# A change to a kernel

A Trainium2 kernel in raw Bass. Each change is traced through the code before it is run; then its result is given, and at the end why.

## The inputs

From the reference program:

~~~python
kernel_name = 'mk_early_fusion_d1_tok_img1024_r4_4797b3'
~~~

The reference program's inputs, by name, type and shape:

~~~text
x: float32 [16, 3, 96, 96]
txt: float32 [16, 128, 256]
L0_tok_W_lin: float32 [256, 768]
L0_tok_b_lin: float32 [256]
L0_tok_class_token: float32 [1, 1, 256]
L0_tok_position_embeddings: float32 [1, 37, 256]
L0_attn_Wq: float32 [256, 256]
L0_attn_Wk: float32 [256, 64]
L0_attn_Wv: float32 [256, 64]
L0_attn_Wo: float32 [256, 256]
L0_ffn_w1: float32 [1024, 256]
L0_ffn_conv_w: float32 [1024, 1, 3]
L0_ffn_conv_b: float32 [1024]
L0_ffn_w2: float32 [256, 1024]
~~~

## The kernel

This version passes the check below. Parts that the changes do not touch are left out, as marked.

~~~python
import numpy as np
from contextlib import ExitStack
import concourse.bass as bass
from concourse import mybir
F32 = mybir.dt.float32
BF16 = mybir.dt.bfloat16
F32R = mybir.dt.float32r
U16 = mybir.dt.uint16
ALU = mybir.AluOpType
ACT = mybir.ActivationFunctionType
AX = mybir.AxisListType
B = 16
CH, IMG, PATCH = 3, 96, 16
GRID = IMG // PATCH
NPATCH = GRID * GRID
TXT = 128
SEQ = 1 + NPATCH + TXT
D = 256
HQ, HKV, HD = 16, 4, 16
REP = HQ // HKV
HALF_WINDOW = 32
HID = 1024
LN_EPS = 1e-5
QMAX = 127.0
CLIP_MIN = 1e-5
PAIRS = B // 2
T = 2 * SEQ
NT = 3
TT = T // NT
KD = D // 128
MH = HID // 128
QB = 30
NB = T // QB
QP = REP * QB
KW = QB + 2 * HALF_WINDOW
SLOTS = 4
GROUPS = [range(g, min(g + SLOTS, NB)) for g in range(0, NB, SLOTS)]
VSTRIDE = 2 * HD
QK = HKV * HD
QGROUPS = REP + 1
KROWS = 2 * CH * PATCH
HALFP = PATCH // 2
NTOK = B * NPATCH
TOKT = -(-NTOK // 128)
LAST_TOK = NTOK - 128 * (TOKT - 1)
MAGIC = 12582912.0
NEG = -1e30
def key_start(j):
    return min(max(QB * j - HALF_WINDOW, 0), T - KW)
C_ID = 0
C_SEL = C_ID + 128
C_ROPE = C_SEL + HKV
C_KVM = C_ROPE + NT * 2 * HD
C_ONE = C_KVM + HKV
C_END = C_ONE + 128
STEP = 11
DEPTH = 5
EMBED, NORM1 = 0, 1
TURN_XN, PROJECT_QK, ROPE = 2, 3, 4
TURN_Q = (5, 6, 8, 9, 10, 10)
PROJECT_V = (11, 12)
V_SPLIT = 8
SCORES = 11
TURN_P, CONTEXT = SCORES + 1, SCORES + 2
CTX_END = [CONTEXT + js[-1] for js in GROUPS]
PICK = [t + 1 + (k == 0) for k, t in enumerate(CTX_END)]
TURN_INV = [t + 2 for t in PICK[:-1]] + [PICK[-1] + 1]
PROJECT_OUT = TURN_INV[-1] + 1
NORM2 = PROJECT_OUT + NT
TURN_XQ = NORM2 + 2
UP = TURN_XQ + 1
TURN_Y, SILU = UP + 2, UP + 3
SCALES2 = SILU + MH
DOWN = SCALES2 + 1
class Counts:
    def __init__(self, eng, n, loads=1):
        self.eng, self.n, self.per_load, self.known, self.older = eng, n, 16 * loads, {}, None
    def value(self, factor, less=0):
        if isinstance(self.n, int):
            return self.n * factor - less
        if (factor, less) not in self.known:
            if less:
                self.known[factor, less] = self.eng.snap(self.value(factor) - less)
            else:
                self.known[factor, less] = self.eng.snap(self.n * factor if factor > 1 else self.n)
        return self.known[factor, less]
    @property
    def pair(self):
        return self.value(1)
    @property
    def dma(self):
        return self.value(16)
    @property
    def loads(self):
        return self.value(self.per_load)
    def block(self, j):
        return self.value(NB, NB - 1 - j)
    def quarter(self, q):
        return self.value(MH // 2, MH // 2 - 1 - q)
    def tile(self, m):
        return self.value(MH, MH - 1 - m)
def in_flight(eng, pairs, loads=1):
    ages = [None if n is None else Counts(eng, n, loads) for n in pairs]
    for young, old in zip(ages, ages[1:]):
        if young is not None:
            young.older = old
    return ages
def due(ages, slot, start, count=1):
    times = [(n, slot + STEP * age - start) for age, n in enumerate(ages) if n is not None]
    return [(n, k) for n, k in times if 0 <= k < count]
def run_pairs(eng, step, loads=1, after_first=None):
    for n in range(1, DEPTH):
        step(in_flight(eng, range(n, 0, -1), loads))
        if n == 1 and after_first is not None:
            after_first()
    with eng.Fori(1, PAIRS - DEPTH + 2) as i:
        step(in_flight(eng, [i + DEPTH - 1 - k for k in range(DEPTH)], loads))
    for n in range(PAIRS + 1, PAIRS + DEPTH):
        step(in_flight(eng, [n - k if n - k <= PAIRS else None for k in range(DEPTH)], loads))
# ... lines 120 to 144 left out
def build(nc, x, txt, w_lin, b_lin, cls, pos, wq, wk, wv, wo, w1, conv_w, conv_b, w2, consts, maskbits, out):
    with ExitStack() as ctx:
        def sb(name, shape, dt=F32):
            return ctx.enter_context(nc.sbuf_tensor(name, shape, dt))
        def sem(name):
            return ctx.enter_context(nc.semaphore(name))
        def sems(name, n):
            return [sem(f"{name}{k}") for k in range(n)]
        tok_dram = nc.dram_tensor("tok_scratch", (NTOK, D), F32, kind="Internal").ap()
        cst = sb("cst", [128, C_END])
        ident = cst[:, C_ID:C_ID + 128]
# ... lines 156 to 172 left out
        base = sb("base", [TT, NT, D])
        def carve(region, offset, rows, shape, dt=F32):
            size = int(np.prod(shape))
            cols = size if dt == F32 else size // 2
            view = region[0:rows, offset:offset + cols]
            if dt != F32:
                view = view.bitcast(dt)
            names = "abcd"[:len(shape)]
            if len(shape) > 1:
                view = view.rearrange(f"p ({' '.join(names)}) -> p {' '.join(names)}", **dict(zip(names, shape)))
            return view, offset + cols
        early = sb("early", [128, 2 * MH * D + MH * D + 2 * CH * PATCH * PATCH + HALFP * D + TOKT * D])
        w1n, at = carve(early, 0, 128, [MH, D])
        w2n, at = carve(early, at, 128, [2, HID])
        w1q, at = carve(early, at, 128, [MH, D], BF16)
        w2q, at = carve(early, at, 128, [2, HID], BF16)
        wlin, at = carve(early, at, 128, [2, CH * PATCH * PATCH])
        wlT, at = carve(early, at, KROWS, [HALFP, D])
        tokp, at = carve(early, at, 128, [TOKT, D])
# ... lines 192 to 212 left out
        qsp = sb("qsp", [TT, NT, QGROUPS, 3, QK])
        q_hl = sb("q_hl", [128, T, REP])
        q_lh = sb("q_lh", [128, T, REP])
        kbd = sb("kbd", [128, HKV, T])
        vw = sb("vw", [KW, NB, HKV, VSTRIDE])
        mx = sb("mx", [QP, 4, HKV])
        sm, at = carve(early, 0, QP, [3, HKV * KW])
        pr, at = carve(early, at, QP, [3, HKV * KW])
        pT, at = carve(early, at, KW, [3, HKV * QP])
        ctxT, at = carve(early, at, 128, [T, REP])
        ctxn, at = carve(early, at, 128, [T, REP])
        rcp = sb("rcp", [QP, 2, SLOTS * HKV])
        rx = sb("rx", [QP, 2, SLOTS, HKV * VSTRIDE])
        h1 = sb("h1", [TT, NT, D])
        h1_old = sb("h1_old", [TT, NT, D])
# ... lines 228 to 239 left out
        u, at = carve(shared, 0, 128, [4, T])
        th, at = carve(shared, at, TT, [2, NT * 128])
        g, at = carve(shared, at, TT, [NT, HID])
        gr, at = carve(shared, at, TT, [HID])
        gq, at = carve(shared, at, TT, [NT, HID], BF16)
        osb, at = carve(shared, at, TT, [NT, D])
# ... lines 246 to 248 left out
        banks = [ctx.enter_context(nc.psum_tensor(f"bank{k}", [128, 512], F32)) for k in range(8)]
        S_BANK, PT_BANK, C_BANK, N_BANK, F_BANK, Z_BANK, YT_BANK, G_BANK = banks
        W_BANKS = [N_BANK, Z_BANK, YT_BANK, G_BANK]
        LAST_Q = 2 * NT - 1
        consts_in, first_tok_out, wts_in, w12_in, cls_in, tok_out = (sem(s) for s in (
            "consts_in", "first_tok_out", "wts_in", "w12_in", "cls_in", "tok_out"))
        img_in = sems("img_in", CH)
        zeroed = sem("zeroed")
        identb_made = sem("identb_made")
        wl_turned, wl_kept = sem("wl_turned"), sem("wl_kept")
        tok_summed, tok_kept = sem("tok_summed"), sem("tok_kept")
        w_absed, w_sumall, w_ternary, w_turned, w_kept = (sem(s) for s in (
            "w_absed", "w_sumall", "w_ternary", "w_turned", "w_kept"))
        setup_chain = sem("setup_chain")
        hin_loaded, embedded = sem("hin_loaded"), sem("embedded")
        h0_young_in, h0_in, h1_old_in = sem("h0_young_in"), sem("h0_in"), sem("h1_old_in")
        stats1, aggr1, var1, rstd1, xn_made = sem("stats1"), sem("aggr1"), sem("var1"), sem("rstd1"), sem("xn_made")
        mean_rstd1, neg_mean1 = sem("mean_rstd1"), sem("neg_mean1")
        xnT_turned, xnT_kept = sems("xnT_turned", KD), sems("xnT_kept", KD)
        qk_done, qk_kept, q_split = sems("qk_done", NT), sems("qk_kept", NT), sems("q_split", NT)
# ... lines 269 to 272 left out
        scored, maxed, shifted, exped, p_turned, pT_kept = (sem(s) for s in (
            "scored", "maxed", "shifted", "exped", "p_turned", "pT_kept"))
        NG = len(GROUPS)
# ... lines 276 to 290 left out
        LOADS_PER_PAIR = 6
        CLS_LOADS = 4 + HKV
        WEIGHT_LOADS = KD * REP + 5
# ... lines 294 to 300 left out
        def wait_apart(eng, semaphore, value):
            eng.wait_ge(zeroed, 1)
            eng.wait_ge(semaphore, value)
        def img_rows(c, half):
            r0 = 2 * c * PATCH + half
            return img[r0:r0 + 2 * PATCH - 1:2, :]
        block = ctx.enter_context(nc.Block())
        @block.sync
        def _(sp):
            sp.dma_start(wlin[:, :, :], w_lin.rearrange("(t p) f -> p t f", p=128)).then_inc(consts_in, 16)
            sp.dma_start(cst[:, :], consts).then_inc(consts_in, 16)
            sp.dma_start(blin[:, :], b_lin.unsqueeze(0).to_broadcast([128, D])).then_inc(consts_in, 16)
            xv = x.rearrange("b c (hp py) w -> c py b hp w", py=PATCH)
            for c in range(CH):
# ... lines 315 to 330 left out
            sp.sem_inc(stored, 16)
            def load(i):
                parts = [
                    (hin[txt0:TT, 0, :], txt_v[i, 0, 0:n00, :]),
                    (hin[0:first2, 1, :], txt_v[i, 0, n00:TXT, :]),
                    (hin[first2 + txt0:TT, 1, :], txt_v[i, 1, 0:n10, :]),
                    (hin[0:TT, 2, :], txt_v[i, 1, n10:TXT, :]),
                    (hin[1:txt0, 0, :], tok_v[i, 0, :, :]),
                    (hin[first2 + 1:first2 + txt0, 1, :], tok_v[i, 1, :, :]),
                ]
                for dst, src in parts:
                    sp.dma_start(dst, src).then_inc(hin_loaded, 16)
# ... lines 343 to 352 left out
            def step(ages, nxt):
                young, att, after_att, ffn, leaving = (list(ages) + [None] * DEPTH)[:DEPTH]
                if nxt is not None:
                    sp.wait_ge(embedded, young.pair)
                    load(nxt)
                if ffn is not None:
                    sp.wait_ge(h1_made[NT - 1], ffn.pair)
                    if leaving is not None:
                        sp.wait_ge(ffn_added[NT - 1], leaving.pair)
                    sp.dma_start(h1_old[:, :, :], h1[:, :, :]).then_inc(h1_old_in, 16)
                if leaving is not None:
                    sp.wait_ge(ffn_added[NT - 1], leaving.pair)
                    sp.dma_start(out_v[leaving.pair - 1], osb[:, :, :]).then_inc(stored, 16)
                if att is not None:
                    if after_att is not None:
                        sp.wait_ge(h1_made[NT - 1], after_att.pair)
                    sp.wait_ge(h0_young_in, att.dma)
                    sp.dma_start(h0[:, :, :], h0_young[:, :, :]).then_inc(h0_in, 16)
                if young is not None:
                    sp.wait_ge(embedded, young.pair)
                    if att is not None:
                        sp.wait_ge(h0_in, att.dma)
                    sp.dma_start(h0_young[:, :, :], emb[:, :, :]).then_inc(h0_young_in, 16)
# ... lines 376 to 383 left out
        def _(pool):
# ... lines 385 to 400 left out
            pool.dma_start(cw[:, :, :], conv_w.rearrange("(m p) o k -> p m (o k)", p=128)).then_inc(wts_in, 16)
            pool.dma_start(cb[:, :], conv_b.rearrange("(m p) -> p m", p=128), allow_slow_non_contiguous=True).then_inc(wts_in, 16)
            pool.dma_start(w1n[:, :, :], w1.rearrange("(m p) d -> p m d", p=128)).then_inc(w12_in, 16)
            pool.dma_start(w2n[:, :, :], w2.rearrange("(t p) h -> p t h", p=128)).then_inc(w12_in, 16)
            pool.wait_ge(cls_in, 16 * CLS_LOADS)
            def embed(n):
                pool.wait_ge(hin_loaded, n.loads)
                if n.older is not None:
                    pool.wait_ge(h0_young_in, n.older.dma)
                nc.gpsimd.tensor_tensor(emb[:, :, :], hin[:, :, :], base[:, :, :], ALU.add).then_inc(embedded, 1)
            def rstd(n, var, ve, rs, done):
                pool.wait_ge(var, n.pair)
                nc.gpsimd.tensor_tensor(rs[:, :], ve[:, :], half_neg[:, :], ALU.pow).then_inc(done, 1)
            def norm1(n):
                pool.wait_ge(rstd1, n.pair)
                nc.gpsimd.tensor_tensor(nm1[:, :], mv1[:, :, 0], rs1[:, :], ALU.mult).then_inc(mean_rstd1, 1)
                wait_apart(pool, mean_rstd1, n.pair)
                nc.gpsimd.tensor_scalar(nb1[:, :], nm1[:, :], -1.0, 1.0, ALU.mult, ALU.mult).then_inc(neg_mean1, 1)
                wait_apart(pool, neg_mean1, n.pair)
                for t in range(NT):
                    o = nc.gpsimd.tensor_scalar(xn[:, t, :], emb[:, t, :], rs1[:, t:t + 1], nb1[:, t:t + 1],
                                                ALU.mult, ALU.add)
                o.then_inc(xn_made, 1)
            def rope(n, t):
# ... lines 425 to 431 left out
                nc.gpsimd.tensor_tensor(rsn[:, :].rearrange("p (h d) -> p h d", h=heads), q_v,
                                        rope_tab[:, t, 1, :].unsqueeze(1).to_broadcast([TT, heads, HD]),
                                        ALU.mult).then_inc(rope_parts[t], 1)
                pool.wait_ge(rope_parts[t], n.pair)
                for e in range(2):
# ... lines 437 to 444 left out
                nc.gpsimd.tensor_tensor(qsp[:, t, :, 1, :].bitcast(F32R), q_v, qsp[:, t, :, 0, :],
                                        ALU.subtract).then_inc(q_split[t], 1)
            def quant_x(n):
                wait_apart(pool, scale1, n.pair)
                for t in range(NT):
                    o = nc.gpsimd.tensor_scalar(xr[:, t, :], xn2[:, t, :], am1[:, 2, t:t + 1], MAGIC,
                                                ALU.mult, ALU.add)
                o.then_inc(x_rounded, 1)
                wait_apart(pool, x_rounded, n.pair)
                nc.gpsimd.tensor_scalar(xq[:, :, :], xr[:, :, :], -MAGIC, 1.0, ALU.add, ALU.mult).then_inc(xq_made, 1)
            def quant_g(n, t):
                wait_apart(pool, scale2, n.pair)
                if t:
                    pool.wait_ge(gq_made[t - 1], n.pair)
                nc.gpsimd.tensor_scalar(gr, g[:, t, :], am2[:, 2, t:t + 1], MAGIC,
                                        ALU.mult, ALU.add).then_inc(g_rounded[t], 1)
                wait_apart(pool, g_rounded[t], n.pair)
                nc.gpsimd.tensor_scalar(gq[:, t, :], gr, -MAGIC, 1.0,
                                        ALU.add, ALU.mult).then_inc(gq_made[t], 1)
            def spread_inv(n, k):
                cnt = len(GROUPS[k])
                pool.wait_ge(sums_inv[k], n.pair)
                nc.gpsimd.tensor_tensor(
                    rx[:, k % 2, 0:cnt, :].rearrange("p j (k v) -> p (j k) v", k=HKV),
                    rcp[:, k % 2, 0:cnt * HKV].unsqueeze(2).to_broadcast([QP, cnt * HKV, VSTRIDE]),
                    ones[0:QP, 0:1].unsqueeze(2).to_broadcast([QP, cnt * HKV, VSTRIDE]),
                    ALU.mult).then_inc(inv_spread[k], 1)
            def step(ages):
                for n in ages[3:]:
                    if n is not None:
                        pool.wait_ge(h1_made[0], n.pair)
                for s in range(STEP):
                    for n, _ in due(ages, s, EMBED):
                        embed(n)
                        rstd(n, var1, ve1, rs1, rstd1)
                    for n, _ in due(ages, s, NORM1):
                        norm1(n)
                    for n, _ in due(ages, s, NORM2 + 1):
                        quant_x(n)
                    for n, _ in due(ages, s, NORM2):
                        rstd(n, var2, ve2, rs2, rstd2)
                    for k in range(NG):
                        for n, _ in due(ages, s, PICK[k]):
                            spread_inv(n, k)
                    for n, t in due(ages, s, SCALES2, NT):
                        quant_g(n, t)
                    for n, t in due(ages, s, ROPE, NT):
                        rope(n, t)
            run_pairs(pool, step, LOADS_PER_PAIR)
        @block.scalar
        def _(act):
# ... lines 496 to 502 left out
            def keep_xnT(n, k):
                act.wait_ge(xnT_turned[k], n.pair)
                nc.scalar.copy(xnT[:, k, :], F_BANK[:, 0:T]).then_inc(xnT_kept[k], 1)
            def keep_qk(n, t):
                act.wait_ge(qk_done[t], n.pair)
                nc.scalar.copy(qk[:, t, :], F_BANK[0:TT, 0:QGROUPS * QK]).then_inc(qk_kept[t], 1)
            def keep_v(n, part):
                j0, j1 = ((0, V_SPLIT), (V_SPLIT, NB))[part]
                act.wait_ge(v_done[part], n.pair)
                nc.scalar.copy(vw[:, j0:j1, :, 0:HD],
                               F_BANK[0:KW, 0:(j1 - j0) * QK].rearrange("p (j k h) -> p j k h", k=HKV, h=HD)
                               ).then_inc(v_kept[part], 1)
            def keep_q(n, load):
                t, dst = load // 2, (q_hl, q_lh)[load % 2]
                act.wait_ge(qT_turned[load], n.pair)
                nc.scalar.copy(dst[:, t * TT:(t + 1) * TT, :].bitcast(F32R),
                               (S_BANK if load == LAST_Q else F_BANK)[:, 0:REP * TT].rearrange("p (r c) -> p c r", r=REP)
                               ).then_inc(qT_kept[load], 1)
            def keep_k(n):
                act.wait_ge(kT_turned, n.pair)
                for kv in range(HKV):
                    o = nc.scalar.activation(kbd[:, kv, :].bitcast(F32R), F_BANK[:, 0:T], ACT.Copy,
                                             scale=kvmask[:, kv:kv + 1])
                o.then_inc(kbd_kept, 1)
            def keep_mid(n):
                act.wait_ge(sT_done, n.pair)
                nc.scalar.copy(sT[:, :], YT_BANK[:, 0:T]).then_inc(sT_kept, 1)
                act.wait_ge(xqT_turned, n.pair)
                nc.scalar.copy(xqT[:, :, :],
                               Z_BANK[:, :].bitcast(BF16)[:, 0:KD * T].rearrange("p (k c) -> p k c", k=KD)
                               ).then_inc(xqT_kept, 1)
            def mid(n, m):
                act.wait_ge(dequanted, n.tile(m))
                nc.scalar.activation(u[:, m % 4, :].rearrange("p (b s) -> p b s", b=2), hp[:, m % 4, :, 1:SEQ + 1],
                                     ACT.Identity, bias=cb[:, m:m + 1], scale=cw[:, m, 1:2]).then_inc(mid_tap, 1)
            def tanh(n, m):
                act.wait_ge(y_turned, n.tile(m))
                if m >= 2:
                    act.wait_ge(silued, n.tile(m - 2))
                nc.scalar.activation(th[:, m % 2, :], YT_BANK[0:TT, 0:NT * 128], ACT.Tanh,
                                     scale=0.5).then_inc(tanhed, 1)
            def exp(n, j):
                act.wait_ge(shifted, n.block(j))
                if j >= 3:
                    act.wait_ge(p_turned, n.block(j - 3))
                nc.scalar.activation(pr[:, j % 3, :], sm[:, j % 3, :], ACT.Exp,
                                     scale=HD ** -0.5).then_inc(exped, 1)
            def keep_pT(n, j):
                act.wait_ge(p_turned, n.block(j))
                nc.scalar.copy(pT[:, j % 3, :], PT_BANK[0:KW, 0:HKV * QP]).then_inc(pT_kept, 1)
            def keep_ctx(n, k):
                js = GROUPS[k]
                act.wait_ge(ctx_done[k], n.pair)
                nc.scalar.copy(ctxT[:, js[0] * QB:(js[-1] + 1) * QB, :],
                               C_BANK[:, 0:len(js) * QP].rearrange("p (q r) -> p q r", r=REP)).then_inc(ctx_kept[k], 1)
            def keep_gqT(n, t):
                act.wait_ge(gqT_turned[t], n.pair)
                if t == 2:
                    act.wait_ge(down_done[0], n.pair)
                nc.scalar.copy(gqT[:, t % 2, :], G_BANK[:, :].bitcast(BF16)[:, 0:MH * TT]).then_inc(gqT_kept[t], 1)
            def keep_ternary():
                for s in range(4):
                    act.wait_ge(w_turned, s + 1)
                    src = W_BANKS[s][:, :].bitcast(BF16)
                    if s < 2:
                        dst = w1T[:, s, :]
                    else:
                        t = s - 2
                        dst = w2T[:, :, t * 128:(t + 1) * 128]
                        src = src.rearrange("p (m d) -> p m d", m=MH)
                    nc.scalar.copy(dst, src).then_inc(w_kept, 1)
            def step(ages):
                for s in range(STEP):
                    for n, j in due(ages, s, SCORES + 1, NB):
                        exp(n, j)
                    for n, m in due(ages, s, TURN_Y, MH):
                        tanh(n, m)
                    for n, t in due(ages, s, PROJECT_QK, 2):
                        keep_qk(n, 2 * t)
                    for n, _ in due(ages, s, TURN_XN):
                        keep_xnT(n, 0)
                    for load in range(2 * NT):
                        for n, _ in due(ages, s, TURN_Q[load]):
                            keep_q(n, load)
                    for n, _ in due(ages, s, TURN_Q[LAST_Q]):
                        keep_k(n)
                    for n, m in due(ages, s, UP, MH):
                        mid(n, m)
                    for n, j in due(ages, s, TURN_P, NB):
                        keep_pT(n, j)
                    for n, _ in due(ages, s, TURN_XN):
                        keep_xnT(n, 1)
                    for n, _ in due(ages, s, PROJECT_QK):
                        keep_qk(n, 1)
                    for n, t in due(ages, s, DOWN, NT):
                        keep_gqT(n, t)
                    for k in range(NG):
                        for n, _ in due(ages, s, CTX_END[k]):
                            keep_ctx(n, k)
                    for part in range(2):
                        for n, _ in due(ages, s, PROJECT_V[part]):
                            keep_v(n, part)
                    for n, _ in due(ages, s, TURN_XQ):
                        keep_mid(n)
            run_pairs(act, step, after_first=keep_ternary)
        @block.vector
        def _(dve):
            link_count = [0]
            def link(o):
                link_count[0] += 1
                o.then_inc(setup_chain, 1)
                dve.wait_ge(setup_chain, link_count[0])
            dve.wait_ge(consts_in, 16 * 3)
            nc.vector.tensor_copy(identb[:, :], ident).then_inc(identb_made, 1)
            for s in range(TOKT):
                rows = 128 if s < TOKT - 1 else LAST_TOK
                dve.wait_ge(tok_summed, s + 1)
                nc.vector.tensor_tensor(tokp[0:rows, s, :], banks[s % 4][0:rows, 0:D], blin[0:rows, :],
                                        ALU.add).then_inc(tok_kept, 1)
            dve.wait_ge(zeroed, 3)
            def ternary_weights():
                dve.wait_ge(w12_in, 32)
                nc.vector.tensor_reduce(wabs[:, 0:1], w1n[:, :, :], axis=AX.XY, op=ALU.add, apply_absolute_value=True)
                nc.vector.tensor_reduce(wabs[:, 1:2], w2n[:, :, :], axis=AX.XY, op=ALU.add,
                                        apply_absolute_value=True).then_inc(w_absed, 1)
                dve.wait_ge(w_sumall, 1)
                link(nc.vector.tensor_scalar(wstat[:, 0:2], banks[7][:, 0:2], 1.0 / (HID * D), CLIP_MIN,
# ... lines 630 to 637 left out
            def stats_of(n, h, st, mv, ve, stats, aggr, var):
                for t in range(NT):
                    o = nc.vector.bn_stats(st[:, t, :], h[:, t, :])
                o.then_inc(stats, 1)
                wait_apart(dve, stats, n.pair)
                for t in range(NT):
                    o = nc.vector.bn_aggr(mv[:, t, :], st[:, t, :])
                o.then_inc(aggr, 1)
                dve.wait_ge(aggr, n.pair)
                nc.vector.tensor_scalar(ve[:, :], mv[:, :, 1], LN_EPS, None, ALU.add).then_inc(var, 1)
            def norm2(n):
                dve.wait_ge(rstd2, n.pair)
                for t in range(NT):
                    o = nc.vector.tensor_scalar(xn2[:, t, :], h1[:, t, :], mv2[:, t, 0:1], rs2[:, t:t + 1],
                                                ALU.subtract, ALU.mult)
                o.then_inc(xn2_made, 1)
                dve.wait_ge(xn2_made, n.pair)
                nc.vector.tensor_reduce(am1[:, 0, :], xn2[:, :, :], axis=AX.X, op=ALU.max,
                                        apply_absolute_value=True).then_inc(max1, 1)
            def scales1(n):
                dve.wait_ge(max1, n.pair)
                nc.vector.tensor_scalar(am1[:, 1, :], am1[:, 0, :], CLIP_MIN, None, ALU.max).then_inc(clip1, 1)
                dve.wait_ge(clip1, n.pair)
                nc.vector.reciprocal(am1[:, 3, :], am1[:, 1, :]).then_inc(inv1, 1)
                dve.wait_ge(inv1, n.pair)
                nc.vector.tensor_scalar(am1[:, 2, :], am1[:, 3, :], QMAX, None, ALU.mult).then_inc(scale1, 1)
                for t in range(NT):
                    o = nc.vector.tensor_scalar(diag[:, t * TT:(t + 1) * TT], ident[0:TT, 0:TT], am1[:, 1, t:t + 1],
                                                w1s[0:TT, 0:1], ALU.mult, ALU.mult)
                o.then_inc(diag_made, 1)
            def dequant(n, m):
                dve.wait_ge(up_done, n.tile(m))
                if m == 0:
                    dve.wait_ge(sT_kept, n.pair)
                nc.vector.tensor_tensor(hp[:, m % 4, :, 1:SEQ + 1],
                                        Z_BANK[:, 0:T].rearrange("p (b s) -> p b s", b=2),
                                        sT[:, :].rearrange("p (b s) -> p b s", b=2), ALU.mult).then_inc(dequanted, 1)
            def tap(n, m, side, after, done):
                dve.wait_ge(after, n.tile(m))
                u_v = u[:, m % 4, :].rearrange("p (b s) -> p b s", b=2)
                nc.vector.scalar_tensor_tensor(out=u_v, in0=hp[:, m % 4, :, side:side + SEQ],
                                               scalar=cw[:, m, side:side + 1], in1=u_v,
                                               op0=ALU.mult, op1=ALU.add).then_inc(done, 1)
            def silu(n, m):
                dve.wait_ge(tanhed, n.tile(m))
                if m == 0 and n.older is not None:
                    dve.wait_ge(g_rounded[NT - 1], n.older.pair)
                nc.vector.scalar_tensor_tensor(out=g[:, :, m * 128:(m + 1) * 128],
                                               in0=th[:, m % 2, :].rearrange("p (t c) -> p t c", t=NT), scalar=1.0,
                                               in1=YT_BANK[0:TT, 0:NT * 128].rearrange("p (t c) -> p t c", t=NT),
                                               op0=ALU.add, op1=ALU.mult).then_inc(silued, 1)
            def two_tiles_max(n, q):
                dve.wait_ge(silued, n.tile(2 * q + 1))
                nc.vector.tensor_reduce(gmax[:, q, :], g[:, :, 256 * q:256 * (q + 1)], axis=AX.X, op=ALU.max,
                                        apply_absolute_value=True).then_inc(two_maxed, 1)
            def scales2(n):
                dve.wait_ge(two_maxed, n.quarter(MH // 2 - 1))
# ... lines 695 to 699 left out
                nc.vector.reciprocal(am2[:, 3, :], am2[:, 1, :]).then_inc(inv2, 1)
                dve.wait_ge(inv2, n.pair)
                nc.vector.tensor_scalar(am2[:, 2, :], am2[:, 3, :], QMAX, None, ALU.mult).then_inc(scale2, 1)
                nc.vector.tensor_scalar(am2[:, 4, :], am2[:, 1, :], w2s[0:TT, 0:1], None, ALU.mult).then_inc(undo2, 1)
            def row_max(n, j):
                dve.wait_ge(scored, n.block(j))
                nc.vector.tensor_reduce(mx[:, j % 4, :],
                                        S_BANK[0:QP, 0:HKV * KW].rearrange("p (k c) -> p k c", k=HKV),
                                        axis=AX.X, op=ALU.max).then_inc(maxed, 1)
            def shift(n, j):
                dve.wait_ge(maxed, n.block(j))
                if j >= 3:
                    dve.wait_ge(exped, n.block(j - 3))
                nc.vector.tensor_tensor(sm[:, j % 3, :].rearrange("p (k c) -> p k c", k=HKV),
                                        S_BANK[0:QP, 0:HKV * KW].rearrange("p (k c) -> p k c", k=HKV),
                                        mx[:, j % 4, :].unsqueeze(2).to_broadcast([QP, HKV, KW]),
                                        ALU.subtract).then_inc(shifted, 1)
            def invert_sums(n, k):
                cnt = len(GROUPS[k]) * HKV
                dve.wait_ge(sums_picked[k], n.pair)
                nc.vector.reciprocal(rcp[:, k % 2, 0:cnt], N_BANK[0:QP, 0:cnt]).then_inc(sums_inv[k], 1)
            def norm_ctx(n, k):
                js = GROUPS[k]
                span = slice(js[0] * QB, (js[-1] + 1) * QB)
                dve.wait_ge(inv_turned[k], n.pair)
                nc.vector.tensor_tensor(ctxn[:, span, :], ctxT[:, span, :],
                                        N_BANK[:, 0:len(js) * QP].rearrange("p (c r) -> p c r", r=REP),
                                        ALU.mult).then_inc(ctx_normed[k], 1)
            def stats1_of(n):
                dve.wait_ge(embedded, n.pair)
                stats_of(n, emb, st1, mv1, ve1, stats1, aggr1, var1)
            def stats2_of(n):
                for t in range(NT):
                    dve.wait_ge(h1_made[t], n.pair)
                stats_of(n, h1, st2, mv2, ve2, stats2, aggr2, var2)
            def add_att(n, t):
                dve.wait_ge(wo_done[t], n.pair)
                if t == 0:
                    dve.wait_ge(h0_in, n.dma)
                    if n.older is not None:
                        dve.wait_ge(h1_old_in, n.older.dma)
                nc.vector.tensor_tensor(h1[:, t, :], N_BANK[0:TT, 0:D], h0[:, t, :],
                                        ALU.add).then_inc(h1_made[t], 1)
            def add_ffn(n, t):
                dve.wait_ge(down_done[t], n.pair)
                if t == 0:
                    dve.wait_ge(undo2, n.pair)
                    dve.wait_ge(h1_old_in, n.dma)
                    dve.wait_ge(stored, n.dma)
                o = nc.vector.scalar_tensor_tensor(out=osb[:, t, :], in0=G_BANK[0:TT, 0:D], scalar=am2[:, 4, t:t + 1],
                                                   in1=h1_old[:, t, :], op0=ALU.mult, op1=ALU.add)
                o.then_inc(ffn_added[t], 1)
            def step(ages):
                for s in range(STEP):
                    for n, m in due(ages, s, SILU, MH):
                        silu(n, m)
                    for n, _ in due(ages, s, NORM2):
                        stats2_of(n)
                    for n, m in due(ages, s, UP + 1, MH):
                        tap(n, m, 0, mid_tap, left_tap)
                    for n, j in due(ages, s, SCORES, NB):
                        row_max(n, j)
                    for n, m in due(ages, s, UP, MH):
                        dequant(n, m)
                    for n, j in due(ages, s, SCORES, NB):
                        shift(n, j)
                    for n, _ in due(ages, s, EMBED):
                        stats1_of(n)
                    for k in range(NG):
                        for n, _ in due(ages, s, PICK[k]):
                            invert_sums(n, k)
                    for n, _ in due(ages, s, NORM2 + 1):
                        scales1(n)
                    for n, m in due(ages, s, SILU, MH):
                        if m % 2:
                            two_tiles_max(n, m // 2)
                    for n, _ in due(ages, s, NORM2):
                        norm2(n)
                    for n, m in due(ages, s, UP + 1, MH):
                        tap(n, m, 2, left_tap, conv_done)
                    for n, t in due(ages, s, DOWN + 1, NT):
                        add_ffn(n, t)
                    for n, t in due(ages, s, PROJECT_OUT, NT):
                        add_att(n, t)
                    for k in range(NG):
                        for n, _ in due(ages, s, TURN_INV[k]):
                            norm_ctx(n, k)
                    for n, _ in due(ages, s, SCALES2 - 1):
                        scales2(n)
                    if s == EMBED and len(ages) == 1:
                        ternary_weights()
            run_pairs(dve, step)
        @block.tensor
        def _(pe):
# ... lines 794 to 802 left out
            for s in range(TOKT):
# ... lines 804 to 806 left out
                for px in range(HALFP):
                    at = HALFP + px + s * 128 * PATCH
                    o = nc.tensor.matmul(banks[s % 4][0:rows, 0:D],
                                         img[:, at:at + PATCH * (rows - 1) + 1:PATCH],
                                         wlT[:, px, :], start=(px == 0), stop=(px == HALFP - 1))
                o.then_inc(tok_summed, 1)
            pe.wait_ge(tok_kept, TOKT)
            pe.wait_ge(wts_in, 16 * WEIGHT_LOADS)
            pe.wait_ge(cls_in, 16 * CLS_LOADS)
            pe.wait_ge(zeroed, 3)
            def sum_weights():
                pe.wait_ge(w_absed, 1)
                nc.tensor.matmul(banks[7][:, 0:2], ones, wabs[:, :], start=True, stop=True).then_inc(w_sumall, 1)
            def turn_ternary():
                pe.wait_ge(identb_made, 1)
                for s in range(4):
                    pe.wait_ge(w_ternary, 1 if s < 2 else 2)
                    dst = W_BANKS[s][:, :].bitcast(BF16)
                    for m in range(MH):
                        src = w1q[:, m, s * 128:(s + 1) * 128] if s < 2 else w2q[:, s - 2, m * 128:(m + 1) * 128]
                        o = nc.tensor.transpose(dst[:, m * 128:(m + 1) * 128], src, identb[:, :])
                    o.then_inc(w_turned, 1)
                pe.wait_ge(w_kept, 4)
            def turn_xn(n, k):
                if k == 0:
                    pe.wait_ge(xn_made, n.pair)
                    if n.older is not None:
                        pe.wait_ge(v_kept[1], n.older.pair)
                else:
                    pe.wait_ge(xnT_kept[k - 1], n.pair)
                for t in range(NT):
                    o = nc.tensor.transpose(F_BANK[:, t * TT:(t + 1) * TT],
                                            xn[:, t, k * 128:(k + 1) * 128], ident[0:TT, 0:TT])
                o.then_inc(xnT_turned[k], 1)
            def project_qk(n, t):
                pe.wait_ge(xnT_kept[KD - 1] if t == 0 else qk_kept[t - 1], n.pair)
                for k in range(KD):
                    o = nc.tensor.matmul(F_BANK[0:TT, 0:QGROUPS * QK], xnT[:, k, t * TT:(t + 1) * TT],
                                         wqk[:, k, :], start=(k == 0), stop=(k == KD - 1))
                o.then_inc(qk_done[t], 1)
            def project_v(n, part):
                j0, j1 = ((0, V_SPLIT), (V_SPLIT, NB))[part]
                pe.wait_ge(v_kept[0] if part else kbd_kept, n.pair)
                for j in range(j0, j1):
                    k0 = key_start(j)
                    for k in range(KD):
                        o = nc.tensor.matmul(F_BANK[0:KW, (j - j0) * QK:(j - j0 + 1) * QK],
                                             xnT[:, k, k0:k0 + KW], wv_sb[:, k, :],
                                             start=(k == 0), stop=(k == KD - 1))
                o.then_inc(v_done[part], 1)
            def turn_q(n, load):
                t, part = load // 2, load % 2
                if part == 0:
                    pe.wait_ge(q_split[t], n.pair)
                if load == LAST_Q:
                    if n.older is not None:
                        pe.wait_ge(shifted, n.older.block(NB - 1))
                else:
                    pe.wait_ge(qT_kept[load - 1] if load else qk_kept[NT - 1], n.pair)
                for r in range(REP):
                    o = nc.tensor.transpose((S_BANK if load == LAST_Q else F_BANK)[:, r * TT:(r + 1) * TT],
                                            qsp[:, t, r, part:part + 2, :].rearrange("p a c -> p (a c)"),
                                            ident[0:TT, 0:TT])
                o.then_inc(qT_turned[load], 1)
            def turn_k(n):
                pe.wait_ge(qT_kept[LAST_Q - 1], n.pair)
                for t in range(NT):
                    o = nc.tensor.transpose(F_BANK[:, t * TT:(t + 1) * TT],
                                            qsp[:, t, REP, 0:2, :].rearrange("p a c -> p (a c)"), ident[0:TT, 0:TT])
                o.then_inc(kT_turned, 1)
            def spread_scale(n):
                pe.wait_ge(diag_made, n.pair)
                if n.older is not None:
                    pe.wait_ge(silued, n.older.tile(MH - 1))
                nc.tensor.matmul(YT_BANK[:, 0:T], ones[0:TT, :], diag[:, :], start=True, stop=True).then_inc(sT_done, 1)
            def turn_xq(n):
                pe.wait_ge(xq_made, n.pair)
                dst = Z_BANK[:, :].bitcast(BF16)
                for k in range(KD):
                    for t in range(NT):
                        o = nc.tensor.transpose(dst[:, k * T + t * TT:k * T + (t + 1) * TT],
                                                xq[:, t, k * 128:(k + 1) * 128], identb[0:TT, 0:TT])
                o.then_inc(xqT_turned, 1)
            def up(n, m):
                if m == 0:
                    pe.wait_ge(xqT_kept, n.pair)
                else:
                    pe.wait_ge(dequanted, n.tile(m - 1))
                for k in range(KD):
                    o = nc.tensor.matmul(Z_BANK[:, 0:T], w1T[:, k, m * 128:(m + 1) * 128], xqT[:, k, :],
                                         start=(k == 0), stop=(k == KD - 1))
                o.then_inc(up_done, 1)
            def turn_y(n, m):
                pe.wait_ge(conv_done, n.tile(m))
                if m == 0:
                    pe.wait_ge(sT_kept, n.pair)
                else:
                    pe.wait_ge(silued, n.tile(m - 1))
                for t in range(NT):
                    o = nc.tensor.transpose(YT_BANK[0:TT, t * 128:(t + 1) * 128],
                                            u[:, m % 4, t * TT:(t + 1) * TT], ident)
                o.then_inc(y_turned, 1)
            def scores(n, j):
                if j == 0:
                    pe.wait_ge(kbd_kept, n.pair)
                else:
                    pe.wait_ge(shifted, n.block(j - 1))
                k0 = key_start(j)
                dst = S_BANK[0:QP, 0:HKV * KW]
                nc.tensor.matmul(dst, identb[0:QP, 0:QP], mask_v[:, j, :].unsqueeze(1).to_broadcast([QP, HKV, KW]),
                                 start=True, stop=False)
                keys = kbd[:, :, k0:k0 + KW].bitcast(F32R)
                nc.tensor.matmul(dst, q_hl[:, j * QB:(j + 1) * QB, :].bitcast(F32R), keys, start=False, stop=False)
                nc.tensor.matmul(dst, q_lh[:, j * QB:(j + 1) * QB, :].bitcast(F32R), keys,
                                 start=False, stop=True).then_inc(scored, 1)
            def turn_p(n, j):
                pe.wait_ge(exped, n.block(j))
                if j:
                    pe.wait_ge(pT_kept, n.block(j - 1))
                for kv in range(HKV):
                    o = nc.tensor.transpose(PT_BANK[0:KW, kv * QP:(kv + 1) * QP],
                                            pr[:, j % 3, kv * KW:(kv + 1) * KW], ident[0:QP, 0:QP])
                o.then_inc(p_turned, 1)
            def context(n, j):
                k = j // SLOTS
                pe.wait_ge(pT_kept, n.block(j))
                if j == 0:
                    pe.wait_ge(v_kept[0], n.pair)
# ... lines 935 to 944 left out
            def pick_row_sums(n, k):
                pe.wait_ge(ctx_kept[k], n.pair)
                if k:
                    pe.wait_ge(ctx_normed[k - 1], n.pair)
                elif n.older is not None:
                    pe.wait_ge(h1_made[NT - 1], n.older.pair)
                for c, j in enumerate(GROUPS[k]):
                    o = nc.tensor.matmul(N_BANK[0:QP, c * HKV:(c + 1) * HKV], ctxT[:, j * QB:(j + 1) * QB, :],
                                         pick_sums, start=True, stop=True)
                o.then_inc(sums_picked[k], 1)
            def turn_inv(n, k):
                pe.wait_ge(inv_spread[k], n.pair)
                for c in range(len(GROUPS[k])):
                    o = nc.tensor.transpose(N_BANK[:, c * QP:(c + 1) * QP], rx[:, k % 2, c, :], ident[0:QP, 0:QP])
                o.then_inc(inv_turned[k], 1)
            def project_out(n, t):
                pe.wait_ge(ctx_normed[NG - 1] if t == 0 else h1_made[t - 1], n.pair)
                for r in range(REP):
                    o = nc.tensor.matmul(N_BANK[0:TT, 0:D], ctxn[:, t * TT:(t + 1) * TT, r], wo_sb[:, r, :],
                                         start=(r == 0), stop=(r == REP - 1))
                o.then_inc(wo_done[t], 1)
            def turn_gq(n, t):
                pe.wait_ge(gq_made[t], n.pair)
                if t:
                    pe.wait_ge(ffn_added[t - 1], n.pair)
                dst = G_BANK[:, :].bitcast(BF16)
                for m in range(MH):
                    o = nc.tensor.transpose(dst[:, m * TT:(m + 1) * TT], gq[:, t, m * 128:(m + 1) * 128],
                                            identb[0:TT, 0:TT])
                o.then_inc(gqT_turned[t], 1)
            def down(n, t):
                pe.wait_ge(gqT_kept[t], n.pair)
                for m in range(MH):
                    o = nc.tensor.matmul(G_BANK[0:TT, 0:D], gqT[:, t % 2, m * TT:(m + 1) * TT], w2T[:, m, :],
                                         start=(m == 0), stop=(m == MH - 1))
                o.then_inc(down_done[t], 1)
            def step(ages):
                for s in range(STEP):
                    for n, j in due(ages, s, SCORES, NB):
                        scores(n, j)
                    for n, m in due(ages, s, UP, MH):
                        up(n, m)
                    for n, _ in due(ages, s, TURN_XN):
                        turn_xn(n, 0)
                    for n, t in due(ages, s, PROJECT_QK, 2):
                        project_qk(n, 2 * t)
                    for load in range(2 * NT):
                        for n, _ in due(ages, s, TURN_Q[load]):
                            turn_q(n, load)
                    for n, _ in due(ages, s, TURN_Q[LAST_Q]):
                        turn_k(n)
                    for n, t in due(ages, s, DOWN + 1, NT):
                        down(n, t)
                    for n, m in due(ages, s, TURN_Y, MH):
                        turn_y(n, m)
                    for n, t in due(ages, s, PROJECT_OUT, NT):
                        project_out(n, t)
                    for k in range(NG):
                        for n, _ in due(ages, s, TURN_INV[k]):
                            turn_inv(n, k)
                        for n, _ in due(ages, s, PICK[k]):
                            pick_row_sums(n, k)
                    for n, j in due(ages, s, TURN_P, NB):
                        turn_p(n, j)
                    for n, _ in due(ages, s, PROJECT_QK):
                        project_qk(n, 1)
                    for n, j in due(ages, s, CONTEXT, NB):
                        context(n, j)
                    if s == TURN_XN and len(ages) == 1:
                        sum_weights()
                    for n, _ in due(ages, s, TURN_XN):
                        turn_xn(n, 1)
                    for n, t in due(ages, s, DOWN, NT):
                        turn_gq(n, t)
                    for part in range(2):
                        for n, _ in due(ages, s, PROJECT_V[part]):
                            project_v(n, part)
                    for n, _ in due(ages, s, TURN_XQ):
                        spread_scale(n)
                        turn_xq(n)
            run_pairs(pe, step, after_first=turn_ternary)
_INS = ['x', 'txt', 'L0_tok_W_lin', 'L0_tok_b_lin', 'L0_tok_class_token', 'L0_tok_position_embeddings',
        'L0_attn_Wq', 'L0_attn_Wk', 'L0_attn_Wv', 'L0_attn_Wo', 'L0_ffn_w1', 'L0_ffn_conv_w', 'L0_ffn_conv_b',
        'L0_ffn_w2']
def kernel(**inputs):
# ... lines 1030 to 1036 left out
    for name, a in [(n, inputs[n]) for n in _INS] + [("consts", table), ("masks", masks)]:
        a = _np.ascontiguousarray(a)
        arrays[f"in_{name}"] = a
        args.append(nc.dram_tensor(f"in_{name}", a.shape, _mybir.dt.from_np(a.dtype), kind="ExternalInput").ap())
    out = nc.dram_tensor("out", (B, SEQ, D), F32, kind="ExternalOutput").ap()
# ... lines 1042 to 1045 left out
~~~

## The check

Each version is built for the chip and then run in the instruction-level simulator with its race detector on. The run must end, and the outputs must be finite and agree with the reference within bounds. A version can fail by a data race, a semaphore race, a deadlock, NaN or inf, wrong values, a read of memory that it has not written, or a refusal by the build. The simulator fills memory that was never written with NaN and refuses most reads of bytes that still belong to an earlier tile. The race detector takes semaphore waits and drains, with what follows from them, as order. Queue order serves between TensorE's matmuls and transposes, except in the row-tile case below; on another engine it does not order a compute instruction's write after an earlier compute instruction's read, whatever the distance. It also counts as data races, when nothing orders them, two engines on one PSUM bank and 32-partition quadrant, reads included; two matmuls from different row tiles of one tiling mode into one bank and quadrant; and two Pool instructions in which different Q7 cores both read or both write the same 16 partitions, the cores being counted from each operand's start partition. A wait on an engine's compute instruction covers its earlier compute instructions. Most reads of SBUF or PSUM bytes last written under another tensor's name are refused, padding included.

## Change 1, to the kernel above

~~~diff
--- before.py
+++ after.py
@@ -216,8 +216,8 @@
         kbd = sb("kbd", [128, HKV, T])
         vw = sb("vw", [KW, NB, HKV, VSTRIDE])
         mx = sb("mx", [QP, 4, HKV])
-        sm, at = carve(early, 0, QP, [3, HKV * KW])
-        pr, at = carve(early, at, QP, [3, HKV * KW])
+        neg_id = sb("neg_id", [QP, QP])
+        pr, at = carve(early, 0, QP, [3, HKV * KW])
         pT, at = carve(early, at, KW, [3, HKV * QP])
         ctxT, at = carve(early, at, 128, [T, REP])
         ctxn, at = carve(early, at, 128, [T, REP])
@@ -254,7 +254,7 @@
             "consts_in", "first_tok_out", "wts_in", "w12_in", "cls_in", "tok_out"))
         img_in = sems("img_in", CH)
         zeroed = sem("zeroed")
-        identb_made = sem("identb_made")
+        identb_made, neg_id_made = sem("identb_made"), sem("neg_id_made")
         wl_turned, wl_kept = sem("wl_turned"), sem("wl_kept")
         tok_summed, tok_kept = sem("tok_summed"), sem("tok_kept")
         w_absed, w_sumall, w_ternary, w_turned, w_kept = (sem(s) for s in (
@@ -545,7 +545,7 @@
                 act.wait_ge(shifted, n.block(j))
                 if j >= 3:
                     act.wait_ge(p_turned, n.block(j - 3))
-                nc.scalar.activation(pr[:, j % 3, :], sm[:, j % 3, :], ACT.Exp,
+                nc.scalar.activation(pr[:, j % 3, :], S_BANK[0:QP, 0:HKV * KW], ACT.Exp,
                                      scale=HD ** -0.5).then_inc(exped, 1)
             def keep_pT(n, j):
                 act.wait_ge(p_turned, n.block(j))
@@ -573,17 +573,19 @@
                     nc.scalar.copy(dst, src).then_inc(w_kept, 1)
             def step(ages):
                 for s in range(STEP):
-                    for n, j in due(ages, s, SCORES + 1, NB):
-                        exp(n, j)
                     for n, m in due(ages, s, TURN_Y, MH):
                         tanh(n, m)
                     for n, t in due(ages, s, PROJECT_QK, 2):
                         keep_qk(n, 2 * t)
                     for n, _ in due(ages, s, TURN_XN):
                         keep_xnT(n, 0)
-                    for load in range(2 * NT):
+                    for load in range(LAST_Q):
                         for n, _ in due(ages, s, TURN_Q[load]):
                             keep_q(n, load)
+                    for n, j in due(ages, s, SCORES, NB):
+                        exp(n, j)
+                    for n, _ in due(ages, s, TURN_Q[LAST_Q]):
+                        keep_q(n, LAST_Q)
                     for n, _ in due(ages, s, TURN_Q[LAST_Q]):
                         keep_k(n)
                     for n, m in due(ages, s, UP, MH):
@@ -614,6 +616,8 @@
                 dve.wait_ge(setup_chain, link_count[0])
             dve.wait_ge(consts_in, 16 * 3)
             nc.vector.tensor_copy(identb[:, :], ident).then_inc(identb_made, 1)
+            nc.vector.tensor_scalar(neg_id[:, :].bitcast(F32R), ident[0:QP, 0:QP], -1.0, None,
+                                    ALU.mult).then_inc(neg_id_made, 1)
             for s in range(TOKT):
                 rows = 128 if s < TOKT - 1 else LAST_TOK
                 dve.wait_ge(tok_summed, s + 1)
@@ -703,17 +707,11 @@
                 nc.vector.tensor_scalar(am2[:, 4, :], am2[:, 1, :], w2s[0:TT, 0:1], None, ALU.mult).then_inc(undo2, 1)
             def row_max(n, j):
                 dve.wait_ge(scored, n.block(j))
-                nc.vector.tensor_reduce(mx[:, j % 4, :],
+                if j >= 4:
+                    dve.wait_ge(shifted, n.block(j - 4))
+                nc.vector.tensor_reduce(mx[:, j % 4, :].bitcast(F32R),
                                         S_BANK[0:QP, 0:HKV * KW].rearrange("p (k c) -> p k c", k=HKV),
                                         axis=AX.X, op=ALU.max).then_inc(maxed, 1)
-            def shift(n, j):
-                dve.wait_ge(maxed, n.block(j))
-                if j >= 3:
-                    dve.wait_ge(exped, n.block(j - 3))
-                nc.vector.tensor_tensor(sm[:, j % 3, :].rearrange("p (k c) -> p k c", k=HKV),
-                                        S_BANK[0:QP, 0:HKV * KW].rearrange("p (k c) -> p k c", k=HKV),
-                                        mx[:, j % 4, :].unsqueeze(2).to_broadcast([QP, HKV, KW]),
-                                        ALU.subtract).then_inc(shifted, 1)
             def invert_sums(n, k):
                 cnt = len(GROUPS[k]) * HKV
                 dve.wait_ge(sums_picked[k], n.pair)
@@ -761,8 +759,6 @@
                         row_max(n, j)
                     for n, m in due(ages, s, UP, MH):
                         dequant(n, m)
-                    for n, j in due(ages, s, SCORES, NB):
-                        shift(n, j)
                     for n, _ in due(ages, s, EMBED):
                         stats1_of(n)
                     for k in range(NG):
@@ -814,6 +810,7 @@
             pe.wait_ge(wts_in, 16 * WEIGHT_LOADS)
             pe.wait_ge(cls_in, 16 * CLS_LOADS)
             pe.wait_ge(zeroed, 3)
+            pe.wait_ge(neg_id_made, 1)
             def sum_weights():
                 pe.wait_ge(w_absed, 1)
                 nc.tensor.matmul(banks[7][:, 0:2], ones, wabs[:, :], start=True, stop=True).then_inc(w_sumall, 1)
@@ -860,7 +857,7 @@
                     pe.wait_ge(q_split[t], n.pair)
                 if load == LAST_Q:
                     if n.older is not None:
-                        pe.wait_ge(shifted, n.older.block(NB - 1))
+                        pe.wait_ge(exped, n.older.block(NB - 1))
                 else:
                     pe.wait_ge(qT_kept[load - 1] if load else qk_kept[NT - 1], n.pair)
                 for r in range(REP):
@@ -910,7 +907,7 @@
                 if j == 0:
                     pe.wait_ge(kbd_kept, n.pair)
                 else:
-                    pe.wait_ge(shifted, n.block(j - 1))
+                    pe.wait_ge(exped, n.block(j - 1))
                 k0 = key_start(j)
                 dst = S_BANK[0:QP, 0:HKV * KW]
                 nc.tensor.matmul(dst, identb[0:QP, 0:QP], mask_v[:, j, :].unsqueeze(1).to_broadcast([QP, HKV, KW]),
@@ -919,6 +916,11 @@
                 nc.tensor.matmul(dst, q_hl[:, j * QB:(j + 1) * QB, :].bitcast(F32R), keys, start=False, stop=False)
                 nc.tensor.matmul(dst, q_lh[:, j * QB:(j + 1) * QB, :].bitcast(F32R), keys,
                                  start=False, stop=True).then_inc(scored, 1)
+            def take_max(n, j):
+                pe.wait_ge(maxed, n.block(j))
+                nc.tensor.matmul(S_BANK[0:QP, 0:HKV * KW], neg_id[:, :].bitcast(F32R),
+                                 mx[:, j % 4, :].bitcast(F32R).unsqueeze(2).to_broadcast([QP, HKV, KW]),
+                                 start=False, stop=True, skip_group_check=True).then_inc(shifted, 1)
             def turn_p(n, j):
                 pe.wait_ge(exped, n.block(j))
                 if j:
@@ -988,9 +990,13 @@
                         turn_xn(n, 0)
                     for n, t in due(ages, s, PROJECT_QK, 2):
                         project_qk(n, 2 * t)
-                    for load in range(2 * NT):
+                    for load in range(LAST_Q):
                         for n, _ in due(ages, s, TURN_Q[load]):
                             turn_q(n, load)
+                    for n, j in due(ages, s, SCORES, NB):
+                        take_max(n, j)
+                    for n, _ in due(ages, s, TURN_Q[LAST_Q]):
+                        turn_q(n, LAST_Q)
                     for n, _ in due(ages, s, TURN_Q[LAST_Q]):
                         turn_k(n)
                     for n, t in due(ages, s, DOWN + 1, NT):
~~~

### Trace

1. The diff, hunk by hunk.
 - `sm` goes. `neg_id` [120,120] F32 is a new SBUF tensor, and `pr`, `pT`, `ctxT`, `ctxn` slide 1128 columns down in `early`.
 - Semaphore `neg_id_made` is new.
 - `exp` reads `S_BANK` instead of `sm`.
 - The ACT step moves `exp` from slot `SCORES + 1` to `SCORES`, between loads 0..4 and load `LAST_Q` of `keep_q`, ahead of `keep_pT`.
 - DVE builds `neg_id`. `row_max` writes `mx` as F32R and waits `shifted` (j-4). `shift` is removed, with its waits on `maxed` and `exped`.
 - PE waits `neg_id_made`. `turn_q` and `scores` wait `exped` instead of `shifted`. `take_max` is added and now increments `shifted`; the PE step issues it before load `LAST_Q`.

2. Constants. SEQ=165, T=330, TT=110, NB=11, QP=120, KW=94, HKV*KW=376 columns, within one 512-column bank. SCORES=11, TURN_P=12, CONTEXT=13, CTX_END=[16,20,23], PICK=[18,21,24], TURN_INV=[20,23,25], PROJECT_OUT=26, NORM2=29, UP=32, TURN_Y=34, DOWN=44. Slot modulo 11 gives `s`; the quotient gives the age.

3. Arithmetic of `take_max`. Stationary -I [120,120] and moving `mx` [120,4,94] give -mx per row and head. The mask matmul has `start=True`, clears the bank's bits in all four quadrants and sets 376 columns; the Trainium skill's PSUM page says a later matmul without the first flag adds where the bit is set. Rounding `mx` to F32R shifts a whole row and head equally, and the normalisation by row sums cancels it. `mx` and `neg_id` are both written through F32R views. The numbers hold.

4. Carving. `pr` is 0..1128, `pT` 1128..2568, `ctxT` 2568..3888, `ctxn` 3888..5208, over `w1n` (0..2048), `w2n` (2048..4096), `w1q` (4096..5120) and the start of `w2q`. Is a weight still being read when `exp(1,0)` writes? `exp(1,0)` waits `shifted`, from PE after `pe.wait_ge(w_kept, 4)`, itself behind `w_turned` and `w_ternary`. All views belong to tensor `early`. Part of `ternary_weights` is left out; the printed chain is enough for the transposes.

5. `S_BANK` order. For block j: `scored` -> `row_max` -> `maxed` -> `take_max` -> `shifted` -> `exp` -> `exped` -> `scores(j+1)`. `scores(n,0)` waits only `kbd_kept`, but that comes from ACT after `keep_q(n,5)`, whose transposes waited `exped` of the older block 10. Each pair of accesses is ordered.

6. `mx` reuse. `row_max(n,0)` writes slot 0, last read by `take_max(older,8)`. It waits `scored`, and a wait on a PE instruction covers earlier ones. For j>=4 the explicit `shifted` wait does it too.

7. Deadlock at slot 10? PE `turn_q(n,5)` waits `exped` for older block 10; ACT `exp(older,10)` stands after `tanh`, which waits on a PE `turn_y` issued after `turn_q`. `tanh` is due at slots 34..41, s=1..8, never s=10. `keep_q` 4 precedes `exp` on ACT and its transpose precedes `take_max` on PE. In slots 1..8, `take_max` needs DVE `row_max`, behind `silu`, which needs only the previous slot's `tanh`. No cycle is found.

8. `pr` reuse across pairs. `exp(n,0)` writes slot 0, last read by `turn_p(older,9)` in PE's previous slot, before `take_max(n,0)`. `exp(n,1)` writes slot 1, read by `turn_p(older,10)` at n's slot 11; `take_max(n,1)` is issued after it. The `shifted` waits cover both.

9. `PT_BANK` across pairs, since `exp` moved past `keep_pT`. `turn_p` writes `PT_BANK` after `pe.wait_ge(exped, n.block(j))`, and only `if j:` does it wait `pT_kept`. So for j=0 just `exped` (n,0) protects the bank from `keep_pT(older,10)`.
 - Before: `keep_pT(older,10)` was at older slot 22, which is n's slot 11, s=0. `exp(n,0)` was at slot 12, s=1, later on ACT, so waiting for it covered the `PT_BANK` read.
 - After: `exp(n,0)` is at slot 11, s=0, and in the ACT step stands ahead of `keep_pT` of the same slot. `exped` for (n,0) no longer says anything about `keep_pT(older,10)`.

10. Does another wait close it? Take n=2, older=1, in the ramp step with ages [3,2,1]. At s=0 PE issues `scores(2,0)`, `take_max(2,0)`, `turn_p(1,10)`, `context(1,9)` and `project_v(2,0)`. At s=1, before `turn_p(2,0)`, it issues `scores(2,1)`, `take_max(2,1)` and `turn_inv(1,1)`.
 - `scores(2,1)` waits `exped` (2,0): ACT ahead of the read.
 - `take_max(2,1)` waits `maxed`: DVE `row_max`, behind `scored` and `shifted`. DVE work due at s=0 and at s=1 before it needs no later ACT result; taps and `silu` belong to age 3, absent here.
 - `turn_inv(1,1)` waits `inv_spread[1]`, leading back to `ctx_kept[1]` at slot 20, earlier.
 - `context(1,9)` waits `pT_kept` (1,9), one block short. Part of `context` is left out; its printed wait for block 9 is this one, and `context(1,10)`, which waits block 10, comes after `turn_p(2,0)` at s=1.
 - `project_v(2,1)` waits `v_kept[0]`, which ACT posts after the read, but PE issues it after `turn_p`.

11. Is it closed in steady state? With an age 4 present, `down(n,0)` at slot 45, s=1, waits `gqT_kept[0]`, posted at s=0 by ACT after `keep_pT`, and precedes `turn_p`. That covers later pairs. Age 4 first exists in the fifth step, so pairs 2 and 3 are unprotected.

12. Nature of the fault. PE writes `PT_BANK[0:94, 0:480]` for (2,0) while ACT may be reading the same columns for (1,10): one bank and quadrants, two engines, unordered. The PSUM page of the Trainium skill calls for a semaphore guard by bank and quadrant. The detector needs no actual overlap in time.

13. Remaining places. `C_BANK` reads have `ctx_kept`; `Z_BANK`, `YT_BANK`, `G_BANK` and `N_BANK` keep their own waits. ACT's loss of a direct DVE wait is made good through `maxed` on PE. `neg_id` costs 480 bytes per partition and `pe.wait_ge(neg_id_made, 1)` guards it.

14. Weighing. No refusal, deadlock or numeric fault follows from the printed lines. The unordered `PT_BANK` pair is met when the second pair begins its attention blocks, so the forecast is a data race between `keep_pT(1,10)` and `turn_p(2,0)`. What remains uncertain is the unseen lines of `context`.

Verdict before the run: it fails with a data race (chance of passing: 6 in 100).

### Result

The version failed with a data race.

~~~text
PsumBankConflict: PSUM bank conflict (core 0): PE WRITE(bank1) and the earlier Activation READ(bank1) both use PSUM bank 1, partitions 0-31, and nothing orders them: the earlier instruction is Activation instruction #65 and engine PE is only synchronized with Activation instructions through #64.
Prior Instruction I-882 : ACT TensorCopy wait:S[p_turned]>=11 out=[dt.float32@early_set+1608:[[11008, 94], [1, 480]]] in=[dt.float32@bank1_set:[[512, 94], [1, 480]]]  update:S[pT_kept]++1
Current Instruction I-2992 :  PE Matmult wait:S[exped]>=12 out=[dt.float32@bank1_set:[[512, 94], [1, 120]]] in=[dt.float32@cst_set:[[360, 120], [1, 120]], dt.float32@early_set:[[11008, 120], [1, 94]]] start_tensor_calc=True stop_tensor_calc=True is_transpose=True tile_size=(128, 128) tile_position=(0, 0) 
~~~

## Trying a fix

Steps 9 to 11 already found this fault. I-882 is the ACT copy of `keep_pT(1,10)`, waiting `p_turned` >= 11; I-2992 is the PE transpose of `turn_p(2,0)`, waiting `exped` >= 12. PE reaches only ACT #64. The repair can supply `pT_kept` of the older pair's last block.

~~~diff
--- before.py
+++ after.py
@@ -926,4 +926,6 @@
                 if j:
                     pe.wait_ge(pT_kept, n.block(j - 1))
+                elif n.older is not None:
+                    pe.wait_ge(pT_kept, n.older.block(NB - 1))
                 for kv in range(HKV):
                     o = nc.tensor.transpose(PT_BANK[0:KW, kv * QP:(kv + 1) * QP],
~~~

For pair 2 the new wait asks `pT_kept` >= 11, which only `keep_pT(1,10)` completes, so the bank read precedes `turn_p(2,0)`. ACT issues that copy at s=0 and PE waits at s=1; its transpose is already issued, so no cycle forms. `context` uses the same block value for the older pair in that slot, so no new register value is needed. The remaining risk is a second fault in later pairs or left-out lines, which seems small. Chance of passing: 90 in 100.

The patched version passed the check.

The pass confirms that the new wait orders the pair within the check; the patched version was not run on a chip. The patch cures the fault. It gives up only the unguarded overlap of `turn_p(n,0)` with the older pair's last `keep_pT`; from pair 4 on `down` already gave that order. Issuing `keep_pT` ahead of `exp` in the ACT step would not do instead, by the printed order: at s=10 `keep_pT(older,9)` would wait for `turn_p(older,9)`, which PE issues after `turn_q(n,5)`, and that waits `exped` of (older,10), then behind `keep_pT(older,9)` on ACT. That is a deadlock; it was not run.

## Why change 1 failed

The deciding rule comes from the check: two engines on one PSUM bank and quadrant need an order, and a wait on an engine's compute instruction covers its earlier compute instructions, not its later ones. In the passing kernel `exp` of a new pair's block 0 came one slot later, behind the older pair's last `keep_pT` on ACT. The Trainium skill's PSUM page says the chip does not arbitrate: an overlap raises `PSUM_COLLISION` and can give wrong reads.

The trace in hindsight. The forecast before the run was right, by the true cause. Steps 9 and 10 decided it. Step 9 holds, and so does what step 10 concludes, but one detail of step 10 is false: `row_max(2,1)` waits `scored` alone, since its wait on `shifted` stands under `if j >= 4:`. That semaphore comes from PE, so no order from ACT was lost or gained. Step 7 is also wrong that `silu` needs only the previous slot's `tanh`: for m=0 with an older pair it waits `g_rounded` too, and a left `tap`, which waits `mid_tap`, stands between `silu` and `row_max`. Both waits look to the previous slot, so no cycle follows. The output offset 1608 in the message equals step 4's 1128 plus one 480-column slot. Steps 10 and 13 leaned on `context`, partly left out; the message settles step 10's doubt, since it names no order from any other wait. Step 11's claim for pair 3 agrees with the printed lines, but no run tested it alone. The patched version's pass supports the arithmetic of step 3 and the other orders within the check, and settles nothing about the chip.

To carry over. When an instruction is moved earlier on its engine, list every instruction it now precedes there, and check each wait on its semaphore elsewhere that used to cover them, above all at the first block of a new pair, where `if j:` skips the direct wait, and in the ramp steps, where later stages are absent.
